# A change to a kernel

A Trainium2 kernel in raw Bass. Each change is traced through the code before it is run; then its result is given, and at the end why.

## The inputs

The reference program's inputs, by name, type and shape:

~~~text
L0_attn_x: float32 [8, 256, 128]
L0_attn_W_in: float32 [256, 128]
L0_attn_W_conv: float32 [128, 1, 4]
L0_attn_b_conv: float32 [128]
L0_attn_W_xproj: float32 [32, 128]
L0_attn_W_dt: float32 [128, 128]
L0_attn_b_dt: float32 [128]
L0_attn_A_log: float32 [128, 16]
L0_attn_ln_gamma: float32 [128]
L0_attn_ln_beta: float32 [128]
L0_attn_W_out: float32 [128, 128]
L0_attn_b_out: float32 [128]
L0_ffn_gate_w: float32 [8, 128]
L0_ffn_gate_up_w: float32 [8, 1024, 128]
L0_ffn_down_w: float32 [8, 128, 512]
~~~

## The kernel

This version passes the check below. Parts that the changes do not touch are left out, as marked.

~~~python
from contextlib import ExitStack
import concourse.bass as bass
from concourse import mybir
ALU = mybir.AluOpType
ACT = mybir.ActivationFunctionType
AX = mybir.AxisListType
F32 = mybir.dt.float32
F32R = mybir.dt.float32r
BF16 = mybir.dt.bfloat16
I32 = mybir.dt.int32
I16 = mybir.dt.int16
U32 = mybir.dt.uint32
P = 128
B, L, D = 8, 256, 128
T = B * L
C = T // P
GROUPS, GC = 4, C // 4
GT = GC * P
E, F, TOPK = 8, 512, 2
# ... lines 20 to 30 stand in the diff
TAPS = 4
PAD = TAPS
# ... lines 33 to 38 left out
Y_AFTER = 3
Y_BANK = (0, 1, 7, 6)
# ... lines 41 to 54 stand in the diff
K_BLOCK = K_TILE + C
K_P = K_BLOCK + J
K_SEL = K_P + 1
K_COLS = K_SEL + 2 * N
V_BCONV, V_BDT, V_GAMMA, V_BETA, V_CONV = 0, 1, 2, 3, 4
V_ALOG = V_CONV + TAPS
V_COLS = V_ALOG + N
M_INX, M_INZ, M_DT, M_OUT, M_BOUT, M_BC = 0, D, 2 * D, 3 * D, 4 * D, 5 * D
# ... lines 63 to 81 stand in the diff
            return ctx.enter_context(nc.sbuf_tensor(name, shape, dt))
        def sem(name):
            return ctx.enter_context(nc.semaphore(name))
        xn_dram = [nc.dram_tensor(f"xn_rows_{l}", (T, D), F32).ap() for l in range(2)]
        y_dram = [nc.dram_tensor(f"expert_rows_{l}", (TOPK * T, D), F32).ap() for l in range(2)]
        ps = ctx.enter_context(nc.psum_tensor("ps", [P, 8, 512], F32))
        consts = sb("consts", [P, K_COLS])
        vectors = sb("vectors", [P, V_COLS])
        mats = sb("mats", [P, M_COLS])
        ident = consts[:, K_IDENT:K_IDENT + P]
        tri_b = sb("tri_b", [P, P], BF16)
# ... lines 93 to 102 stand in the diff
        conv_w = sb("conv_w", [P, TAPS, P])
        out_g = sb("out_g", [P, P])
        out_w = sb("out_w", [P, P])
        out_c = sb("out_c", [P, P])
        beta_b = sb("beta_b", [P, P])
# ... lines 108 to 126 left out
        ldiff = sb("ldiff", [P, C])
        e2 = sb("e2", [P, C])
# ... lines 129 to 134 left out
        slot = sb("slot", [P, C, E])
# ... lines 136 to 151 left out
        le_end = sb("le_end", [P, NT, E])
# ... lines 153 to 173 stand in the diff
        soft = shared[:, 0:4 * GT]
        c_row = shared[:, 4 * GT:8 * GT].rearrange("p (r t) -> p r t", r=4)
        bc = sb("bc", [P, T], BF16)
        bc_rest = hidden[0:2 * 2 * N, 2, :]
# ... lines 178 to 188 stand in the diff
        xnT_padded = sem("xnT_padded")
        var_ready, rstd_ready, shift_ready = sem("var_ready"), sem("rstd_ready"), sem("shift_ready")
        xn_ready, xn_last_ready = sem("xn_ready"), sem("xn_last_ready")
        xn_turned, xnT_ready = sem("xn_turned"), sem("xnT_ready")
        xn_stored = [sem(f"xn_stored_{g}") for g in range(GROUPS)]
        lgT_ready, lgT_copied = sem("lgT_ready"), sem("lgT_copied")
        logits_ready, ldiff_ready, e2_ready = sem("logits_ready"), sem("ldiff_ready"), sem("e2_ready")
        picked_ready, prefix_ready = sem("picked_ready"), sem("prefix_ready")
        onehot_ready, onehot_used = sem("onehot_ready"), sem("onehot_used")
        index_ready = sem("index_ready")
        gathered = [sem(f"gathered_{r}") for r in range(RING)]
        scattered = [sem(f"scattered_{r}") for r in range(RING)]
# ... lines 201 to 208 stand in the diff
        xz_done, silu_done, gate_ready = sem("xz_done"), sem("silu_done"), sem("gate_ready")
        proj_done, abs_done, exp_done, log_done = sem("proj_done"), sem("abs_done"), sem("exp_done"), sem("log_done")
        pos_done = sem("pos_done")
        dg_ready, bc_hi_done, bc_rest_done, bc_mid_done, bc_ready = (
            sem("dg_ready"), sem("bc_hi_done"), sem("bc_rest_done"), sem("bc_mid_done"), sem("bc_ready"))
        cb_added, decay_padded, delta_ready = sem("cb_added"), sem("decay_padded"), sem("delta_ready")
        pool_delta_ready, pool_dg_ready = sem("pool_delta_ready"), sem("pool_dg_ready")
        b_spread, c_spread, c_copied, decay_ready = sem("b_spread"), sem("c_spread"), sem("c_copied"), sem("decay_ready")
        bx_ready, h_ready, hc_ready, hc_summed = sem("bx_ready"), sem("h_ready"), sem("hc_ready"), sem("hc_summed")
        yT_ready, y_turned, out_done, out_added = sem("yT_ready"), sem("y_turned"), sem("out_done"), sem("out_added")
        out_scaled_s = sem("out_scaled")
        yvar_ready, yrstd_ready = sem("yvar_ready"), sem("yrstd_ready")
        stored = sem("stored")
# ... lines 222 to 225 left out
        def y_bank(q):
            if isinstance(q, int):
                return ps[:, 7 - q % 2, :]
# ... lines 229 to 247 stand in the diff
            for g in range(GROUPS):
                sp.dma_start(x[:, grp(g), :], x_in[:, grp(g), :]).then_inc(x_loaded[g], 16)
                if g == 0:
# ... lines 251 to 258 stand in the diff
                for g in range(GROUPS):
# ... lines 260 to 275 stand in the diff
            for g in range(GROUPS):
                sp.wait_ge(x_moved, GROUPS + g + 1)
                sp.dma_start(out[:, grp(g), :], x[:, grp(g), :]).then_inc(stored, 16)
            sp.wait_ge(stored, 16 * GROUPS)
        @block.gpsimd
        def _(pool):
# ... lines 282 to 289 left out
            pool.memset(xnT[:, :, 0:PAD], 0.0).then_inc(xnT_padded, 1)
# ... lines 291 to 299 left out
            def ffn(l):
                t0 = l * NT
                def get(t):
                    r = t % RING
                    if t >= RING:
                        pool.wait_ge(x_turned, t0 + t - RING + 1)
                    pool.indirect_dma_start(
                        out=xg[:, r, :], out_offset=None, in_=xn_dram[l],
                        in_offset=bass.IndirectOffsetOnAxis(ap=get_i[:, t:t + 1].bitcast(U32), axis=0),
                        bounds_check=T - 1, oob_is_err=False).then_inc(gathered[r], 16)
                def put(t):
                    pool.wait_ge(y_ready, t0 + t + 1)
                    pool.indirect_dma_start(
                        out=y_dram[l], in_=ysb[:, t % RING, :], in_offset=None,
                        out_offset=bass.IndirectOffsetOnAxis(ap=put_i[:, t:t + 1].bitcast(U32), axis=0),
                        bounds_check=TOPK * T - 1, oob_is_err=False).then_inc(scattered[t % RING], 16)
                pool.wait_ge(index_ready, l + 1)
                for g in range(GROUPS):
# ... lines 318 to 330 stand in the diff
                                   spread(half_w[:, 1, grp(g)], 2, [P, GC, D]), ALU.mult).then_inc(y_scaled[1], 1)
            def mamba():
# ... lines 333 to 340 left out
                pool.wait_ge(setup_copied, 3)
                pool.wait_ge(xn_ready, 2 * GROUPS)
                pool.tensor_tensor(x[:], x[:], spread(out_c[:], 1, [P, C, D]), ALU.add).then_inc(cb_added, 1)
                pool.wait_ge(cb_added, 1)
                for q in range(DVE_DELTAS, GROUPS):
                    cols = slice(q * GT, (q + 1) * GT)
# ... lines 347 to 351 left out
                    pool.tensor_tensor(gate[:, cols], gate[:, cols], delta[:, cols], ALU.mult).then_inc(pool_dg_ready, 1)
                    pool.wait_ge(pool_dg_ready, q - DVE_DELTAS + 1)
                def step(k, n, ring_new):
                    pool.wait_ge(h_ready, k + 1)
                    pool.wait_ge(c_copied, k + 1)
                    if not ring_new:
                        pool.wait_ge(hc_summed, k - 3)
                    pool.tensor_tensor(hc[:, n % 4, :], hs[:, n % 4, :], c_row[:, n % 4, :],
                                       ALU.mult).then_inc(hc_ready, 1)
                for n in range(N):
                    step(n, n, n < 4)
# ... lines 363 to 372 stand in the diff
                rsqrt_y(g)
# ... lines 374 to 379 left out
        def _(act):
# ... lines 381 to 392 left out
            def copy_logits(g):
# ... lines 394 to 396 left out
                nc.scalar.copy(lgT[:, g % 2, :], ps[0:E, LGT_BANK, :]).then_inc(lgT_copied, 1)
# ... lines 398 to 404 left out
            def scale_experts(l, g):
# ... lines 406 to 408 left out
                                             scale=half_w[:, 0, g * GC + c:g * GC + c + 1])
# ... lines 410 to 461 stand in the diff
                    if q >= 2:
# ... lines 463 to 465 left out
                def split_bc(q):
                    cols = slice(q * GT, (q + 1) * GT)
                    act.wait_ge(proj_done, q + 1)
                    if q < GROUPS - 1:
                        nc.scalar.copy(bc[0:BCR, cols], ps[0:BCR, BC_BANK[q], :]).then_inc(bc_hi_done, 1)
                    nc.scalar.activation(soft[:, cols], ps[:, DT_BANK[q], :], ACT.Abs,
                                         bias=vectors[:, V_BDT:V_BDT + 1]).then_inc(abs_done, 1)
                    if q < GROUPS - 1:
                        act.wait_ge(bc_rest_done, q + 1)
                        nc.scalar.copy(bc[0:2 * 2 * N, cols], bc_rest).then_inc(bc_mid_done, 1)
                def exp_minus(cols, groups):
                    act.wait_ge(abs_done, groups)
                    nc.scalar.activation(soft[:, cols], soft[:, cols], ACT.Exp, scale=-1.0).then_inc(exp_done, 1)
# ... lines 479 to 496 left out
                for q in range(GROUPS):
                    cols = slice(q * GT, (q + 1) * GT)
# ... lines 499 to 503 left out
                def copy_c(k, n, first, ring_new):
# ... lines 505 to 509 left out
                    nc.scalar.copy(c_row[:, n % 4, :], ps[:, 2 + n % 2, :]).then_inc(c_copied, 1)
# ... lines 511 to 523 left out
                for n in range(N):
# ... lines 525 to 546 stand in the diff
                scale_output(g)
            for g in range(ACT_GROUPS):
                normalise(g)
            for g in range(GROUPS):
                copy_turned(2, g)
# ... lines 552 to 557 stand in the diff
        @block.tensor
        def _(pe):
            def keep_clock(n, bank=SPARE_BANK):
                for _ in range(n):
                    pe.matmul(ps[:, bank, :], ones_b[:], spread(ones_b[:], 1, [P, F // P, P]), start=True, stop=True)
            def turn_group(s, g):
                wait_normalised(pe, s, g)
                if g >= 2:
                    pe.wait_ge(xnT_ready, s * GROUPS + g - 1)
# ... lines 567 to 579 stand in the diff
                    at = 2 * g + c // 2, PAD + (c % 2) * P
                    m = pe.matmul(ps[:, LOGITS_BANK[g], (g * GC + c) * E:(g * GC + c + 1) * E],
                                  xnT[:, at[0], at[1]:at[1] + P], mats[:, M_GATE:M_GATE + E],
# ... lines 583 to 590 left out
            def logits_back(g):
                pe.wait_ge(lgT_copied, g + 1)
                for c in range(GC):
# ... lines 594 to 600 stand in the diff
                pe.matmul(ps[:, 3, 0:w], tri_b[:], flat, start=True, stop=False)
# ... lines 602 to 607 stand in the diff
                        j = g * JP + i
# ... lines 609 to 681 stand in the diff
                        pe.wait_ge(gate_ready, q - 1)
                    pe.wait_ge(xnT_ready, GROUPS + q + 1)
                    for k in range(TAPS):
                        start = PAD - TAPS + 1 + k
# ... lines 686 to 689 left out
                def through_w_dt(q):
                    cols = slice(q * GT, (q + 1) * GT)
# ... lines 692 to 769 left out
                for j in range(GROUPS + 2):
                    if j < GROUPS:
                        turn_group(2, j)
                    if 1 <= j < GROUPS + 1:
# ... lines 774 to 780 stand in the diff
                if g < GROUPS:
                    turn_group(0, g)
# ... lines 783 to 798 stand in the diff
            order = [0]
# ... lines 800 to 803 left out
            def statistics(rows, g, ready_sem, var=var_e):
# ... lines 805 to 810 left out
                dve.tensor_scalar(var[:, grp(g)], mv[:, grp(g), 1], EPS, None, ALU.add).then_inc(ready_sem, 1)
# ... lines 812 to 825 left out
            def route(l):
# ... lines 827 to 874 left out
                                      ALU.is_equal).then_inc(onehot_ready, 1)
# ... lines 876 to 882 stand in the diff
                dve.tensor_scalar(half_w[:, 0], den[:], 0.5, None, ALU.mult)
                chain(dve.tensor_tensor(half_w[:, 1], den[:], e2[:], ALU.mult))
                chain(dve.tensor_scalar(half_w[:, 1], half_w[:, 1], 0.5, None, ALU.mult))
                dve.wait_ge(onehot_used, (l + 1) * GROUPS)
                chain(dve.tensor_copy(ids[:], ps[:, 4, 0:NT]))
                chain(dve.scalar_tensor_tensor(out=put_f[:], in0=ids[:], scalar=float(P), in1=ps[:, 4, NT:2 * NT],
                                               op0=ALU.mult, op1=ALU.add))
                chain(dve.tensor_scalar(put_i[:], put_f[:], float((J + 1) * P), None, ALU.add))
# ... lines 891 to 934 stand in the diff
                    i = dve.tensor_tensor(x[:, grp(g), :], x[:, grp(g), :], ybuf[g][:, k], ALU.add)
# ... lines 936 to 939 left out
            def mamba():
                def gate_product(q):
                    dve.wait_ge(silu_done, q + 1)
                    dve.tensor_tensor(gate[:, q * GT:(q + 1) * GT], ps[:, Z_BANK + q % 2, :], silu[:, q % 2, :],
                                      ALU.mult).then_inc(gate_ready, 1)
                def split_bc(q):
                    cols = slice(q * GT, (q + 1) * GT)
# ... lines 947 to 985 left out
                def add_delta(q):
                    cols = slice(q * GT, (q + 1) * GT)
                    dve.wait_ge(log_done, q + 1)
                    dve.tensor_tensor(delta[:, cols], delta[:, cols], soft[:, cols], ALU.add).then_inc(delta_ready, 1)
                def gate_delta(q):
                    cols = slice(q * GT, (q + 1) * GT)
# ... lines 992 to 1060 left out
            dve.wait_ge(consts_in_s, 16)
# ... lines 1062 to 1068 left out
            normalise(0, GROUPS - 1)
# ... lines 1070 to 1089 stand in the diff
            ffn(1)
            for g in range(GROUPS):
                add_experts(1, g)
_INS = ["x_rows", "experts", "consts", "vectors", "mats"]
# ... lines 1094 to 1132 left out
~~~

## The check

Each version is built for the chip and then run in the instruction-level simulator with its race detector on. The run must end, and the outputs must be finite and agree with the reference within bounds. A version can fail by a data race, a semaphore race, a deadlock, NaN or inf, wrong values, a read of memory that it has not written, or a refusal by the build. The simulator fills memory that was never written with NaN and refuses most reads of bytes that still belong to an earlier tile.

## Change 1, to the kernel above

~~~diff
--- before.py
+++ after.py
@@ -20,11 +20,15 @@
 FC = F // P
 J = TOPK * C
 NT = (T * TOPK - E) // P + E
-RING = 3
+RING = 6
 UNROLL = 6
 HEAD = 8
 LOOPS = (NT - 1 - HEAD) // UNROLL
+TURN_AHEAD, TURN_H_AFTER, DOWN_AFTER = 2, 1, 2
+PUT_AFTER = RING + TURN_AHEAD + DOWN_AFTER
+PER_SLOT = tuple(len(range(r, NT, RING)) for r in range(RING))
 HALVES = slice(0, F // 2), slice(F // 2, F)
+GATE_AND_UP = slice(0, F), slice(F, 2 * F)
 GU = 2 * F
 WCOLS = GU + FC * D
 N = 16
@@ -41,14 +45,13 @@
 TURN_BANK = (0, 0, 0)
 LGT_BANK = 7
 LOGITS_BANK = (2, 2, 4, 4)
-ARRIVALS = 4
-DVE_EXPERTS = (0, 2, 7)
-POOL_EXPERTS = tuple(e for e in range(E) if e not in DVE_EXPERTS)
+EARLY_EXPERTS = 5
 ACT_GROUPS = 2
 DVE_DELTAS = 3
-H_BANK = (3, 6, 7)
-RESULT_BANK = (4, 5)
-SPARE_BANK = 5
+X_BANK, GATE_BANK, UP_BANK, HT_BANK, RESULT_BANK = 0, (1, 3), (2, 6), 7, (4, 5)
+SETUP_BANK = 3, 1, 7
+SPLIT_BANK = 5, 6
+SPARE_BANK = 1
 B_LAG, C_LAG = 5, 4
 K_IOTA, K_TRI, K_CENTRE, K_IDENT = 0, P, 2 * P, 3 * P
 K_TILE = 4 * P
@@ -63,19 +66,19 @@
 M_GATE = M_BC + BCR
 M_COLS = M_GATE + E
 assert GU == 2 * FC * D
-assert HEAD + LOOPS * UNROLL == NT - 1 and UNROLL % RING == 0 and UNROLL % 2 == 0
+assert HEAD + LOOPS * UNROLL == NT - 1 and UNROLL % RING == 0 and UNROLL % 6 == 0
 def past(value):
     return not isinstance(value, int) or value > 0
 def tile_steps(engine, step):
-    def peeled(i):
-        step(i, i % RING, i % 2, lambda k: (i + k) // RING)
-    for i in range(1, HEAD):
-        peeled(i)
+    for i in range(HEAD):
+        step(i, i % UNROLL, lambda k: (i + k) // RING)
     with engine.Fori(0, LOOPS) as m:
         for u in range(UNROLL):
-            step(m * UNROLL + (HEAD + u), (HEAD + u) % RING, (HEAD + u) % 2,
+            step(m * UNROLL + (HEAD + u), (HEAD + u) % UNROLL,
                  lambda k: m * (UNROLL // RING) + (HEAD + u + k) // RING)
-    peeled(NT - 1)
+    step(NT - 1, (NT - 1) % UNROLL, lambda k: (NT - 1 + k) // RING)
+def within(t):
+    return not isinstance(t, int) or t < NT
 def macaron_block(nc, x_in, experts_in, consts_in, vectors_in, mats_in, out):
     with ExitStack() as ctx:
         def sb(name, shape, dt=F32):
@@ -93,10 +96,11 @@
         ones_b = sb("ones_b", [P, P], BF16)
         sel_b = sb("sel_b", [P, 2 * N], BF16)
         ones_f = sb("ones_f", [P, E])
-        staging = sb("staging", [P, 2, WCOLS])
         w_hi = sb("w_hi", [P, E, GU], F32R)
         w_lo = sb("w_lo", [P, E, GU], F32R)
-        w_down = sb("w_down", [P, E, FC, 2, D], F32R)
+        w_down = sb("w_down", [P, E, FC * D])
+        minus_ident = sb("minus_ident", [P, P], F32R)
+        ring_space = sb("ring_space", [P, 6 * GT])
         neg_half = sb("neg_half", [P, C])
         table_use = sb("table_use", [P, 4])
         conv_rows = sb("conv_rows", [P, TAPS, P])
@@ -153,21 +157,16 @@
         exp_f = sb("exp_f", [P, NT])
         weights_i = sb("weights_i", [P, NT], I32)
         xg = sb("xg", [P, RING, D])
-        xT_hi = sb("xT_hi", [P, RING, P], F32R)
-        xT_lo = sb("xT_lo", [P, RING, P], F32R)
-        hidden = sb("hidden", [P, WCOLS // F, F])
-        gelu, hact = hidden[:, 0, :], hidden[:, 1, :]
-        hT_hi = sb("hT_hi", [P, RING, F], F32R)
-        hT_lo = sb("hT_lo", [P, RING, F], F32R)
+        xT_hi = sb("xT_hi", [P, 3, P], F32R)
+        xT_lo = sb("xT_lo", [P, 3, P], F32R)
+        hidden = sb("hidden", [P, 4, F])
+        gelu, hact = hidden[:, 0:2], hidden[:, 2:4]
+        hT = sb("hT", [P, 3, F])
         ysb = sb("ysb", [P, RING, D])
         ids = sb("ids", [P, NT])
         gate = sb("gate", [P, T])
-        ring_space = staging[:].rearrange("p a b -> p (a b)")
-        ya = ring_space[:, 0:2 * D].rearrange("p (h d) -> p h d", h=2)
         ybuf = [rows.rearrange("p (k c d) -> p k c d", k=TOPK, c=GC) for rows in
                 [ring_space[:, i * TOPK * GT:(i + 1) * TOPK * GT] for i in range(3)] + [gate[:, 0:TOPK * GT]]]
-        arrival = [staging[:, 0, :], staging[:, 1, :], gate[:, 0:WCOLS],
-                   hidden[:].rearrange("p r f -> p (r f)")]
         delta = xn[:].rearrange("p c d -> p (c d)")
         hc = shared[:, 0:4 * GT].rearrange("p (r t) -> p r t", r=4)
         silu = shared[:, 4 * GT:6 * GT].rearrange("p (r t) -> p r t", r=2)
@@ -178,11 +177,12 @@
         rings = ring_space[:, 0:6 * GT].rearrange("p (r t) -> p r t", r=6)
         lgT = shared[0:E, 4 * GT:6 * GT].rearrange("p (r t) -> p r t", r=2)
         out_scaled = shared[:, 0:4 * GT].rearrange("p (q t) -> p q t", q=GROUPS)
-        bx, hs = [rings[:, 0], rings[:, 1], gelu, hact], rings[:, 2:6]
+        bx, hs = [rings[:, 0], rings[:, 1], gelu[:, 0], gelu[:, 1]], rings[:, 2:6]
         consts_in_s, vectors_in_s, mats_in_s = sem("consts_loaded"), sem("vectors_loaded"), sem("mats_loaded")
         x_loaded = [sem(f"x_loaded_{g}") for g in range(GROUPS)]
-        w_loaded = [sem(f"w_loaded_{i}") for i in range(ARRIVALS)]
-        w_hi_done, w_lo_by_dve, w_lo_by_pool = sem("w_hi_done"), sem("w_lo_by_dve"), sem("w_lo_by_pool")
+        w_loaded, down_loaded = [sem(f"w_loaded_{e}") for e in range(E)], sem("down_loaded")
+        w_hi_done, w_rest_made, w_lo_done = sem("w_hi_done"), sem("w_rest_made"), sem("w_lo_done")
+        minus_ident_ready = sem("minus_ident_ready")
         dve_order, act_order, pool_order = sem("dve_order"), sem("act_order"), sem("pool_order")
         consts_ready = sem("consts_ready")
         setup_mm, setup_copied = sem("setup_mm"), sem("setup_copied")
@@ -201,8 +201,8 @@
         x_turned, xT_hi_done, xT_ready = sem("x_turned"), sem("xT_hi_done"), sem("xT_ready")
         gate_done, gelu_done = sem("gate_done"), sem("gelu_done")
         up_done, hact_done = sem("up_done"), sem("hact_done")
-        h_turned, hT_hi_done, hT_ready = sem("h_turned"), sem("hT_hi_done"), sem("hT_ready")
-        down_done, ya_done, y_ready = sem("down_done"), sem("ya_done"), sem("y_ready")
+        h_turned, hT_ready = sem("h_turned"), sem("hT_ready")
+        down_done, y_ready = sem("down_done"), sem("y_ready")
         y_loaded = [sem(f"y_loaded_{g}") for g in range(GROUPS)]
         y_scaled = [sem("y_scaled_by_act"), sem("y_scaled_by_pool")]
         x_moved = sem("x_moved")
@@ -229,19 +229,11 @@
             return ps[:, bass.ds(q + 5, 1), :].rearrange("p o t -> p (o t)")
         def grp(g):
             return slice(g * GC, (g + 1) * GC)
-        def result(half, cols):
-            return ps[:, RESULT_BANK[half], cols]
         def wait_normalised(engine, s, g):
             if s == 2 and g >= ACT_GROUPS:
                 engine.wait_ge(xn_last_ready, g - ACT_GROUPS + 1)
             else:
                 engine.wait_ge(xn_ready, s * GROUPS + g + 1)
-        def w_rest(engine, e, done):
-            engine.wait_ge(w_hi_done, e + 1)
-            come = arrival[e % ARRIVALS]
-            engine.tensor_tensor(w_lo[:, e, :], come[:, 0:GU], w_hi[:, e, :].bitcast(F32), ALU.subtract)
-            engine.tensor_tensor(w_down[:, e, :, 1, :], come[:, GU:WCOLS].rearrange("p (f d) -> p f d", f=FC),
-                                 w_down[:, e, :, 0, :].bitcast(F32), ALU.subtract).then_inc(done, 1)
         block = ctx.enter_context(nc.Block())
         @block.sync
         def _(sp):
@@ -251,8 +243,8 @@
                     sp.dma_start(consts[:], consts_in).then_inc(consts_in_s, 16)
             sp.dma_start(mats[:], mats_in).then_inc(mats_in_s, 16)
             sp.dma_start(vectors[:], vectors_in).then_inc(vectors_in_s, 16)
-            for e in range(ARRIVALS):
-                sp.dma_start(arrival[e], experts_in[:, e, :]).then_inc(w_loaded[e], 16)
+            for e in range(EARLY_EXPERTS):
+                sp.dma_start(w_lo[:, e, :].bitcast(F32), experts_in[:, e, 0:GU]).then_inc(w_loaded[e], 16)
             for l in range(2):
                 rows = xn_dram[l].rearrange("(c p) d -> p c d", p=P)
                 y_rows = y_dram[l].rearrange("(k c p) d -> p k c d", k=TOPK, p=P)
@@ -260,16 +252,11 @@
                     wait_normalised(sp, 2 * l, g)
                     sp.dma_start(rows[:, grp(g), :], xn[:, grp(g), :]).then_inc(xn_stored[g], 16)
                 if l == 0:
-                    for e in range(ARRIVALS, E):
-                        before = e - ARRIVALS
-                        sp.wait_ge(w_hi_done, before + 1)
-                        if before in DVE_EXPERTS:
-                            sp.wait_ge(w_lo_by_dve, DVE_EXPERTS.index(before) + 1)
-                        else:
-                            sp.wait_ge(w_lo_by_pool, POOL_EXPERTS.index(before) + 1)
-                        sp.dma_start(arrival[e % ARRIVALS], experts_in[:, e, :]).then_inc(w_loaded[e % ARRIVALS], 16)
+                    for e in range(EARLY_EXPERTS, E):
+                        sp.dma_start(w_lo[:, e, :].bitcast(F32), experts_in[:, e, 0:GU]).then_inc(w_loaded[e], 16)
+                    sp.dma_start(w_down[:], experts_in[:, :, GU:WCOLS]).then_inc(down_loaded, 16)
                 for r in range(RING):
-                    sp.wait_ge(scattered[r], 16 * (l + 1) * (NT // RING))
+                    sp.wait_ge(scattered[r], 16 * (l + 1) * PER_SLOT[r])
                 for g in range(GROUPS):
                     for k in range(TOPK):
                         sp.dma_start(ybuf[g][:, k], y_rows[:, k, grp(g), :]).then_inc(y_loaded[g], 16)
@@ -318,13 +305,11 @@
                     pool.wait_ge(xn_stored[g], 16 * (l + 1))
                 for t in range(RING):
                     get(t)
-                for t in range(RING, NT + RING):
+                for t in range(RING, NT + PUT_AFTER):
                     if t < NT:
                         get(t)
-                    if t >= 2 * RING:
-                        put(t - 2 * RING)
-                for t in range(NT - RING, NT):
-                    put(t)
+                    if t >= PUT_AFTER:
+                        put(t - PUT_AFTER)
             def scale_experts(l, g):
                 pool.wait_ge(y_loaded[g], 16 * TOPK * (l + 1))
                 pool.tensor_tensor(ybuf[g][:, 1], ybuf[g][:, 1],
@@ -363,10 +348,10 @@
                 with pool.Fori(1, GROUPS) as q:
                     for n in range(N):
                         step(q * N + n, n, False)
+            pool.wait_ge(consts_in_s, 16)
+            pool.tensor_scalar(minus_ident[:], ident, -1.0, None, ALU.mult).then_inc(minus_ident_ready, 1)
             for g in range(GROUPS):
                 rsqrt(0, g)
-            for e in POOL_EXPERTS:
-                w_rest(pool, e, w_lo_by_pool)
             ffn(0)
             mamba()
             for g in range(GROUPS):
@@ -410,52 +395,39 @@
                 i.then_inc(y_scaled[0], 1)
             def load_table(function, i):
                 nc.scalar.activation(table_use[:, i:i + 1], consts[:, 0:1], function)
-            def split_weights(e):
-                act.wait_ge(w_loaded[e % ARRIVALS], 16 * (e // ARRIVALS + 1))
-                come = arrival[e % ARRIVALS]
-                nc.scalar.copy(w_hi[:, e, :], come[:, 0:GU])
-                nc.scalar.copy(w_down[:, e, :, 0, :], come[:, GU:WCOLS].rearrange("p (f d) -> p f d", f=FC)
-                               ).then_inc(w_hi_done, 1)
+            def second_weight(l):
+                act.wait_ge(ldiff_ready, l + 1)
+                nc.scalar.activation(e2[:], ldiff[:], ACT.Exp).then_inc(e2_ready, 1)
             def ffn(l):
                 t0 = l * NT
-                act.wait_ge(ldiff_ready, l + 1)
-                nc.scalar.activation(e2[:], ldiff[:], ACT.Exp).then_inc(e2_ready, 1)
-                load_table(ACT.Gelu, 2 + l)
-                def x_hi(t, r):
+                def x_hi(t, slot):
                     act.wait_ge(x_turned, t0 + t + 1)
-                    if past(t0 + t - RING + 1):
-                        act.wait_ge(up_done, t0 + t - RING + 1)
-                    nc.scalar.copy(xT_hi[:, r, :], ps[:, 0, 0:P]).then_inc(xT_hi_done, 1)
-                def act_gelu(t):
+                    if past(t0 + t - 2):
+                        act.wait_ge(up_done, t0 + t - 2)
+                    nc.scalar.copy(xT_hi[:, slot % 3, :], ps[:, X_BANK, 0:P]).then_inc(xT_hi_done, 1)
+                def act_gelu(t, slot):
                     act.wait_ge(gate_done, t0 + t + 1)
-                    if past(t0 + t):
-                        act.wait_ge(hact_done, 2 * (t0 + t))
+                    if past(t0 + t - 1):
+                        act.wait_ge(hact_done, 2 * (t0 + t - 1))
                     for half in HALVES:
-                        nc.scalar.activation(gelu[:, half], ps[:, 1, half], ACT.Gelu).then_inc(gelu_done, 1)
-                def h_hi(t, r):
+                        nc.scalar.activation(gelu[:, slot % 2, half], ps[:, GATE_BANK[slot % 2], half], ACT.Gelu
+                                             ).then_inc(gelu_done, 1)
+                def hT_copy(t, slot):
                     act.wait_ge(h_turned, t0 + t + 1)
-                    if past(t0 + t - RING + 1):
-                        act.wait_ge(down_done, t0 + t - RING + 1)
-                    nc.scalar.copy(hT_hi[:, r, :], ps[:, H_BANK[r], :]).then_inc(hT_hi_done, 1)
-                def y_first(t, half):
-                    act.wait_ge(down_done, t0 + t + 1)
-                    if past(t0 + t - 1):
-                        act.wait_ge(y_ready, t0 + t - 1)
-                    nc.scalar.copy(ya[:, half], result(half, slice(0, D))).then_inc(ya_done, 1)
-                def step(i, r, half, rounds):
-                    if not (isinstance(i, int) and i == NT - 1):
-                        x_hi(i + 1, (r + 1) % RING)
-                    act_gelu(i)
-                    h_hi(i - 1, (r - 1) % RING)
-                    if not (isinstance(i, int) and i == 1):
-                        y_first(i - 2, half)
-                x_hi(0, 0)
-                act_gelu(0)
-                x_hi(1, 1)
+                    if past(t0 + t - 2):
+                        act.wait_ge(down_done, t0 + t - 2)
+                    nc.scalar.copy(hT[:, slot % 3, :], ps[:, HT_BANK, :]).then_inc(hT_ready, 1)
+                def step(i, slot, rounds):
+                    act_gelu(i, slot)
+                    if past(i - TURN_H_AFTER + 1):
+                        hT_copy(i - TURN_H_AFTER, slot - TURN_H_AFTER)
+                    if within(i + TURN_AHEAD):
+                        x_hi(i + TURN_AHEAD, slot + TURN_AHEAD)
+                for t in range(TURN_AHEAD):
+                    x_hi(t, t)
                 tile_steps(act, step)
-                h_hi(NT - 1, (NT - 1) % RING)
-                y_first(NT - 2, (NT - 2) % 2)
-                y_first(NT - 1, (NT - 1) % 2)
+                for t in range(NT - TURN_H_AFTER, NT):
+                    hT_copy(t, t % UNROLL)
             def mamba():
                 def input_silu(q):
                     act.wait_ge(xz_done, q + 1)
@@ -525,22 +497,34 @@
                     copy_c((GROUPS - 1) * N + n, n, False, False)
                     if n + 1 < N:
                         decay(GROUPS - 1, n + 1)
+            def hi_part(e):
+                act.wait_ge(w_loaded[e], 16)
+                nc.scalar.copy(w_hi[:, e, :], w_lo[:, e, :].bitcast(F32)).then_inc(w_hi_done, 1)
+            def lo_part(e):
+                for i, half in enumerate(GATE_AND_UP):
+                    act.wait_ge(w_rest_made, 2 * e + i + 1)
+                    nc.scalar.copy(w_lo[:, e, half], ps[:, SPLIT_BANK[i], :]).then_inc(w_lo_done, 1)
             for g in range(GROUPS):
                 copy_turned(0, g)
-                if g:
-                    split_weights(g - 1)
-            for e in range(GROUPS - 1, E):
-                split_weights(e)
-            act.wait_ge(setup_mm, 1)
-            nc.scalar.copy(conv_w[:].rearrange("p a b -> p (a b)"), ps[:, 5, :]).then_inc(setup_copied, 1)
-            act.wait_ge(setup_mm, 2)
-            nc.scalar.copy(out_w[:], ps[:, 6, 0:P]).then_inc(setup_copied, 1)
+            for e in range(E):
+                hi_part(e)
+                if e:
+                    lo_part(e - 1)
+                if e == E - 2:
+                    second_weight(0)
+            lo_part(E - 1)
+            act.wait_ge(vectors_in_s, 16)
             nc.scalar.activation(neg_a[:], vectors[:, V_ALOG:V_ALOG + N], ACT.Exp).then_inc(act_order, 1)
             order[0] += 1
             act.wait_ge(act_order, order[0])
             nc.scalar.mul(neg_a[:], neg_a[:], -1.0).then_inc(act_order, 1)
             order[0] += 1
             act.wait_ge(act_order, order[0])
+            load_table(ACT.Gelu, 2)
+            act.wait_ge(setup_mm, 1)
+            nc.scalar.copy(conv_w[:].rearrange("p a b -> p (a b)"), ps[:, SETUP_BANK[0], :]).then_inc(setup_copied, 1)
+            act.wait_ge(setup_mm, 2)
+            nc.scalar.copy(out_w[:], ps[:, SETUP_BANK[1], 0:P]).then_inc(setup_copied, 1)
             ffn(0)
             mamba()
             for g in range(GROUPS):
@@ -552,6 +536,8 @@
                 if g:
                     copy_logits(g - 1)
             copy_logits(GROUPS - 1)
+            second_weight(1)
+            load_table(ACT.Gelu, 3)
             ffn(1)
             for g in range(GROUPS):
                 scale_experts(1, g)
@@ -567,13 +553,17 @@
                 for c in range(GC):
                     t = pe.transpose(ps[:, TURN_BANK[s] + g % 2, c * P:(c + 1) * P], xn[:, g * GC + c, :], ident)
                 t.then_inc(xn_turned, 1)
-            gu_hi, gu_lo = (w[:].rearrange("p e w -> p (e w)") for w in (w_hi, w_lo))
-            dn_hi_lo = w_down[:].rearrange("p e f s d -> p (e f s d)")
-            def split_product(acc, x_hi, x_lo, first, expert):
-                cols = bass.ds(expert, F)
-                pe.matmul(acc, x_hi, gu_hi[:, first:][:, cols], start=True, stop=False)
-                pe.matmul(acc, x_hi, gu_lo[:, first:][:, cols], start=False, stop=False)
-                return pe.matmul(acc, x_lo, gu_hi[:, first:][:, cols], start=False, stop=True)
+            flat_hi, flat_lo, flat_down = (w[:].rearrange("p e w -> p (e w)") for w in (w_hi, w_lo, w_down))
+            def split_weights(e):
+                pe.wait_ge(w_hi_done, e + 1)
+                if e == 0:
+                    pe.wait_ge(minus_ident_ready, 1)
+                for i, half in enumerate(GATE_AND_UP):
+                    if e:
+                        pe.wait_ge(w_lo_done, 2 * (e - 1) + i + 1)
+                    pe.matmul(ps[:, SPLIT_BANK[i], :], ident, w_lo[:, e, half].bitcast(F32), start=True, stop=False)
+                    pe.matmul(ps[:, SPLIT_BANK[i], :], minus_ident[:], w_hi[:, e, half],
+                              start=False, stop=True).then_inc(w_rest_made, 1)
             def logits(g):
                 pe.wait_ge(xnT_ready, g + 1)
                 for c in range(GC):
@@ -594,7 +584,7 @@
                     m = pe.transpose(ps[:, LOGITS_BANK[g], (g * GC + c) * E:(g * GC + c + 1) * E],
                                      lgT[:, g % 2, c * P:(c + 1) * P], ident[0:E, 0:E])
                 m.then_inc(logits_ready, 1)
-            def route(l):
+            def prefix(l):
                 pe.wait_ge(picked_ready, l + 1)
                 flat = picked[:].rearrange("p c e -> p (c e)")
                 w = (C + 1) * E
@@ -602,6 +592,7 @@
                 for s in range(1, C + 1):
                     m = pe.matmul(ps[:, 3, s * E:w], ones_b[:], flat[:, 0:w - s * E], start=False, stop=(s == C))
                 m.then_inc(prefix_ready, 1)
+            def onehot(l):
                 for g in range(GROUPS):
                     pe.wait_ge(onehot_ready, l * GROUPS + g + 1)
                     for i in range(JP):
@@ -609,73 +600,82 @@
                         m = pe.matmul(ps[:, 4, 0:2 * NT], in_row[:, g % 2, :, i],
                                       ids_rhs[:, :, g, :, i], start=(j == 0), stop=(j == J - 1))
                     m.then_inc(onehot_used, 1)
+            def setup():
+                pe.wait_ge(consts_ready, 1)
+                for k in range(TAPS):
+                    m = pe.transpose(ps[:, SETUP_BANK[0], k * P:(k + 1) * P], conv_rows[:, k, :], ident)
+                m.then_inc(setup_mm, 1)
+                pe.matmul(ps[:, SETUP_BANK[1], 0:P], consts[:, K_CENTRE:K_CENTRE + P], out_g[:],
+                          start=True, stop=True).then_inc(setup_mm, 1)
+                pe.matmul(ps[:, SETUP_BANK[2], 0:P], beta_b[:], mats[:, M_OUT:M_OUT + D],
+                          start=True, stop=True).then_inc(setup_mm, 1)
             def ffn(l):
                 t0 = l * NT
-                def turn_x(t, r, n):
-                    pe.wait_ge(gathered[r], (l * (NT // RING) + n + 1) * 16)
+                def turn_x(t, slot, n):
+                    r = slot % RING
+                    pe.wait_ge(gathered[r], (l * PER_SLOT[r] + n + 1) * 16)
                     if past(t0 + t):
                         pe.wait_ge(xT_ready, t0 + t)
-                    pe.transpose(ps[:, 0, 0:P], xg[:, r, :], ident).then_inc(x_turned, 1)
-                def gate_p(t, r, expert):
+                    pe.transpose(ps[:, X_BANK, 0:P], xg[:, r, :], ident).then_inc(x_turned, 1)
+                def split_product(acc, slot, expert, first):
+                    hi, lo = (w[:, bass.ds(expert + first, F)] for w in (flat_hi, flat_lo))
+                    pe.matmul(acc, xT_hi[:, slot % 3, :], hi, start=True, stop=False)
+                    pe.matmul(acc, xT_hi[:, slot % 3, :], lo, start=False, stop=False)
+                    return pe.matmul(acc, xT_lo[:, slot % 3, :], hi, start=False, stop=True)
+                def gate_up(t, slot):
+                    expert = weights_at(slot, GU)
                     pe.wait_ge(xT_ready, t0 + t + 1)
+                    if past(t0 + t - 1):
+                        pe.wait_ge(gelu_done, 2 * (t0 + t - 1))
+                    split_product(ps[:, GATE_BANK[slot % 2], :], slot, expert, 0).then_inc(gate_done, 1)
+                    if past(t0 + t - 1):
+                        pe.wait_ge(hact_done, 2 * (t0 + t - 1))
+                    split_product(ps[:, UP_BANK[slot % 2], :], slot, expert, F).then_inc(up_done, 1)
+                def turn_h(t, slot):
                     if past(t0 + t):
-                        pe.wait_ge(gelu_done, 2 * (t0 + t))
-                    split_product(ps[:, 1, :], xT_hi[:, r, :], xT_lo[:, r, :], 0, expert).then_inc(gate_done, 1)
-                def up_p(t, r, expert):
-                    if past(t0 + t):
-                        pe.wait_ge(hact_done, 2 * (t0 + t))
-                    split_product(ps[:, 2, :], xT_hi[:, r, :], xT_lo[:, r, :], F, expert).then_inc(up_done, 1)
-                def turn_h(t, r):
-                    if past(t0 + t - RING + 1):
-                        pe.wait_ge(hT_ready, t0 + t - RING + 1)
+                        pe.wait_ge(hT_ready, t0 + t)
                     for f in range(FC):
                         if f % 2 == 0:
                             pe.wait_ge(hact_done, 2 * (t0 + t) + f // 2 + 1)
-                        m = pe.transpose(ps[:, H_BANK[r], f * P:(f + 1) * P], hact[:, f * P:(f + 1) * P], ident)
+                        m = pe.transpose(ps[:, HT_BANK, f * P:(f + 1) * P], hact[:, slot % 2, f * P:(f + 1) * P], ident)
                     m.then_inc(h_turned, 1)
-                def down_p(t, r, half):
-                    expert = weights_at(r)
+                def down(t, slot):
+                    expert = weights_at(slot, FC * D)
                     pe.wait_ge(hT_ready, t0 + t + 1)
                     if past(t0 + t - 1):
                         pe.wait_ge(y_ready, t0 + t - 1)
                     for f in range(FC):
-                        w = dn_hi_lo[:, 2 * f * D:]
-                        pe.matmul(result(half, slice(0, 2 * D)), hT_hi[:, r, f * P:(f + 1) * P], w[:, bass.ds(expert, 2 * D)],
-                                  start=(f == 0), stop=False, skip_group_check=True)
-                        m = pe.matmul(result(half, slice(0, D)), hT_lo[:, r, f * P:(f + 1) * P], w[:, bass.ds(expert, D)],
-                                      start=False, stop=(f == FC - 1), skip_group_check=True)
+                        m = pe.matmul(ps[:, RESULT_BANK[slot % 2], 0:D], hT[:, slot % 3, f * P:(f + 1) * P],
+                                      flat_down[:, bass.ds(expert + f * D, D)], start=(f == 0), stop=(f == FC - 1))
                     m.then_inc(down_done, 1)
-                def read_expert(t, r):
-                    pe.reg_load(weights_reg[r], weights_i[0:1, bass.ds(t, 1)])
-                def weights_at(r):
-                    return pe.snap(weights_reg[r], min_val=0, max_val=(E - 1) * GU)
+                def read_expert(t, slot):
+                    pe.reg_load(weights_reg[slot % UNROLL], weights_i[0:1, bass.ds(t, 1)])
+                def weights_at(slot, width):
+                    return pe.snap(weights_reg[slot % UNROLL], min_val=0, max_val=E - 1) * width
                 pe.wait_ge(index_ready, l + 1)
                 keep_clock(6)
-                pe.wait_ge(w_lo_by_dve, len(DVE_EXPERTS))
-                pe.wait_ge(w_lo_by_pool, len(POOL_EXPERTS))
+                if l == 0:
+                    setup()
                 read_expert(0, 0)
-                read_expert(1, 1)
-                turn_x(0, 0, 0)
-                first = weights_at(0)
-                gate_p(0, 0, first)
-                up_p(0, 0, first)
-                turn_x(1, 1, 0)
-                def step(i, r, half, rounds):
-                    after = (r + 1) % RING
-                    expert = weights_at(r)
-                    if not (isinstance(i, int) and i == NT - 1):
-                        turn_x(i + 1, after, rounds(1))
-                    gate_p(i, r, expert)
-                    turn_h(i - 1, (r - 1) % RING)
-                    up_p(i, r, expert)
-                    if not (isinstance(i, int) and i == 1):
-                        down_p(i - 2, (r - 2) % RING, half)
-                    if not (isinstance(i, int) and i == NT - 1):
-                        read_expert(i + 1, after)
+                for t in range(TURN_AHEAD):
+                    turn_x(t, t, 0)
+                pe.wait_ge(w_lo_done, 2 * E)
+                pe.wait_ge(down_loaded, 16)
+                def step(i, slot, rounds):
+                    if within(i + 1):
+                        read_expert(i + 1, slot + 1)
+                    gate_up(i, slot)
+                    if past(i - TURN_H_AFTER + 1):
+                        turn_h(i - TURN_H_AFTER, slot - TURN_H_AFTER)
+                    if within(i + TURN_AHEAD):
+                        turn_x(i + TURN_AHEAD, slot + TURN_AHEAD, rounds(TURN_AHEAD))
+                    if past(i - DOWN_AFTER + 1):
+                        down(i - DOWN_AFTER, slot - DOWN_AFTER)
                 tile_steps(pe, step)
-                turn_h(NT - 1, (NT - 1) % RING)
-                down_p(NT - 2, (NT - 2) % RING, (NT - 2) % 2)
-                down_p(NT - 1, (NT - 1) % RING, (NT - 1) % 2)
+                for t in range(NT - TURN_H_AFTER, NT):
+                    turn_h(t, t % UNROLL)
+                for t in range(NT - DOWN_AFTER, NT):
+                    down(t, t % UNROLL)
             def mamba():
                 def through_w_in(q):
                     if q >= 2:
@@ -774,7 +774,7 @@
                         logits_turned(j - 1)
                     if j >= 2:
                         logits_back(j - 2)
-            weights_reg = [pe.alloc_register(f"weights_{r}") for r in range(RING)]
+            weights_reg = [pe.alloc_register(f"weights_{r}") for r in range(UNROLL)]
             pe.wait_ge(consts_in_s, 16)
             pe.wait_ge(xnT_padded, 1)
             for g in range(GROUPS + 1):
@@ -783,16 +783,18 @@
                 if g:
                     pe.wait_ge(mats_in_s, 16)
                     logits(g - 1)
-            pe.wait_ge(consts_ready, 1)
-            for k in range(TAPS):
-                m = pe.transpose(ps[:, 5, k * P:(k + 1) * P], conv_rows[:, k, :], ident)
-            m.then_inc(setup_mm, 1)
-            pe.matmul(ps[:, 6, 0:P], consts[:, K_CENTRE:K_CENTRE + P], out_g[:], start=True, stop=True).then_inc(setup_mm, 1)
-            pe.matmul(ps[:, 7, 0:P], beta_b[:], mats[:, M_OUT:M_OUT + D], start=True, stop=True).then_inc(setup_mm, 1)
-            route(0)
+            for e in range(3):
+                split_weights(e)
+            prefix(0)
+            for e in range(3, 5):
+                split_weights(e)
+            onehot(0)
+            for e in range(5, E):
+                split_weights(e)
             ffn(0)
             mamba()
-            route(1)
+            prefix(1)
+            onehot(1)
             ffn(1)
         @block.vector
         def _(dve):
@@ -876,7 +878,7 @@
                 chain(dve.tensor_tensor(le_end[:], spread(consts[:, K_IOTA:K_IOTA + NT], 2, [P, NT, E]),
                                         spread(tile_end[:], 1, [P, NT, E]), ALU.is_ge))
                 chain(dve.tensor_reduce(exp_f[:], le_end[:], AX.X, ALU.add))
-                dve.tensor_scalar(weights_i[:], exp_f[:], float(E - 1), float(GU), ALU.min, ALU.mult)
+                dve.tensor_scalar(weights_i[:], exp_f[:], float(E - 1), None, ALU.min)
                 dve.wait_ge(e2_ready, l + 1)
                 chain(dve.tensor_scalar(den[:], e2[:], 1.0, None, ALU.add))
                 chain(dve.reciprocal(den[:], den[:]))
@@ -891,44 +893,37 @@
                 dve.tensor_scalar(get_i[:], put_i[:], T - 1, None, ALU.bitwise_and).then_inc(index_ready, 1)
             def ffn(l):
                 t0 = l * NT
-                def x_lo(t, r):
+                def x_lo(t, slot):
                     dve.wait_ge(xT_hi_done, t0 + t + 1)
-                    if past(t0 + t - RING + 1):
-                        dve.wait_ge(up_done, t0 + t - RING + 1)
-                    dve.tensor_tensor(xT_lo[:, r, :], ps[:, 0, 0:P], xT_hi[:, r, :].bitcast(F32),
+                    if past(t0 + t - 2):
+                        dve.wait_ge(up_done, t0 + t - 2)
+                    dve.tensor_tensor(xT_lo[:, slot % 3, :], ps[:, X_BANK, 0:P], xT_hi[:, slot % 3, :].bitcast(F32),
                                       ALU.subtract).then_inc(xT_ready, 1)
-                def h_act(t):
+                def h_act(t, slot):
                     dve.wait_ge(up_done, t0 + t + 1)
-                    if past(t0 + t):
-                        dve.wait_ge(h_turned, t0 + t)
+                    if past(t0 + t - 1):
+                        dve.wait_ge(h_turned, t0 + t - 1)
                     for i, half in enumerate(HALVES):
                         dve.wait_ge(gelu_done, 2 * (t0 + t) + i + 1)
-                        dve.tensor_tensor(hact[:, half], ps[:, 2, half], gelu[:, half], ALU.mult).then_inc(hact_done, 1)
-                def h_lo(t, r):
-                    dve.wait_ge(hT_hi_done, t0 + t + 1)
-                    if past(t0 + t - RING + 1):
-                        dve.wait_ge(down_done, t0 + t - RING + 1)
-                    dve.tensor_tensor(hT_lo[:, r, :], ps[:, H_BANK[r], :], hT_hi[:, r, :].bitcast(F32),
-                                      ALU.subtract).then_inc(hT_ready, 1)
-                def y_sum(t, r, half, n):
-                    dve.wait_ge(ya_done, t0 + t + 1)
-                    if past(l * (NT // RING) + n):
-                        dve.wait_ge(scattered[r], (l * (NT // RING) + n) * 16)
-                    dve.tensor_tensor(ysb[:, r, :], result(half, slice(D, 2 * D)), ya[:, half], ALU.add).then_inc(y_ready, 1)
-                def step(i, r, half, rounds):
-                    if not (isinstance(i, int) and i == NT - 1):
-                        x_lo(i + 1, (r + 1) % RING)
-                    h_act(i)
-                    h_lo(i - 1, (r - 1) % RING)
-                    if not (isinstance(i, int) and i == 1):
-                        y_sum(i - 2, (r - 2) % RING, half, rounds(-2))
-                x_lo(0, 0)
-                h_act(0)
-                x_lo(1, 1)
+                        dve.tensor_tensor(hact[:, slot % 2, half], ps[:, UP_BANK[slot % 2], half], gelu[:, slot % 2, half],
+                                          ALU.mult).then_inc(hact_done, 1)
+                def y_copy(t, slot, n):
+                    r = slot % RING
+                    dve.wait_ge(down_done, t0 + t + 1)
+                    if past(l * PER_SLOT[r] + n):
+                        dve.wait_ge(scattered[r], (l * PER_SLOT[r] + n) * 16)
+                    dve.tensor_copy(ysb[:, r, :], ps[:, RESULT_BANK[slot % 2], 0:D]).then_inc(y_ready, 1)
+                def step(i, slot, rounds):
+                    h_act(i, slot)
+                    if within(i + TURN_AHEAD):
+                        x_lo(i + TURN_AHEAD, slot + TURN_AHEAD)
+                    if past(i - DOWN_AFTER + 1):
+                        y_copy(i - DOWN_AFTER, slot - DOWN_AFTER, rounds(-DOWN_AFTER))
+                for t in range(TURN_AHEAD):
+                    x_lo(t, t)
                 tile_steps(dve, step)
-                h_lo(NT - 1, (NT - 1) % RING)
-                y_sum(NT - 2, (NT - 2) % RING, (NT - 2) % 2, (NT - 2) // RING)
-                y_sum(NT - 1, (NT - 1) % RING, (NT - 1) % 2, (NT - 1) // RING)
+                for t in range(NT - DOWN_AFTER, NT):
+                    y_copy(t, t % UNROLL, t // RING)
             def add_experts(l, g):
                 for k in range(TOPK):
                     dve.wait_ge(y_scaled[k], l * GROUPS + g + 1)
@@ -1070,20 +1065,18 @@
             dve.tensor_copy(iota_x[:], spread(consts[:, K_IOTA:K_IOTA + P], 2, [P, P, JP]))
             dve.tensor_scalar(tile_x[:], spread(consts[:, K_IOTA:K_IOTA + NT], 2, [P, NT, JP]), float(P), None, ALU.mult)
             dve.tensor_copy(block_b[:], consts[:, K_BLOCK:K_BLOCK + J])
+            dve.wait_ge(xnT_padded, 1)
+            route(0)
             dve.wait_ge(mats_in_s, 16)
             dve.wait_ge(vectors_in_s, 16)
-            dve.wait_ge(xnT_padded, 1)
             for k in range(TAPS):
                 dve.tensor_scalar(conv_rows[:, k, :], mats[:, M_INX:M_INX + D], vectors[:, V_CONV + k:V_CONV + k + 1],
                                   None, ALU.mult)
             dve.tensor_scalar(out_g[:], mats[:, M_OUT:M_OUT + D], vectors[:, V_GAMMA:V_GAMMA + 1], None, ALU.mult)
             dve.tensor_copy(beta_b[:], vectors[:, V_BETA:V_BETA + 1].to_broadcast([P, P])).then_inc(consts_ready, 1)
-            for e in DVE_EXPERTS[:-1]:
-                w_rest(dve, e, w_lo_by_dve)
-            route(0)
-            w_rest(dve, DVE_EXPERTS[-1], w_lo_by_dve)
             dve.wait_ge(setup_mm, 3)
-            dve.tensor_tensor(out_c[:], ps[:, 7, 0:P], mats[:, M_BOUT:M_BOUT + D], ALU.add).then_inc(setup_copied, 1)
+            dve.tensor_tensor(out_c[:], ps[:, SETUP_BANK[2], 0:P], mats[:, M_BOUT:M_BOUT + D], ALU.add
+                              ).then_inc(setup_copied, 1)
             ffn(0)
             mamba()
             route(1)
~~~

### Trace

1. Hunks in order.
- Constants: RING 3→6. New TURN_AHEAD=2, TURN_H_AFTER=1, DOWN_AFTER=2, PUT_AFTER, PER_SLOT and GATE_AND_UP. Banks are renamed: X 0, GATE (1,3), UP (2,6), HT 7, RESULT (4,5), SETUP (3,1,7), SPLIT (5,6), SPARE 1.
- `tile_steps`: the head runs from 0, then a `Fori`, then tile NT-1. `within` is new.
- Buffers: `staging` and `arrival` go. `ring_space` and `minus_ident` are new. `w_down` becomes one F32 copy, `hidden` has 4 rows, `hT` has 3 slots, `xg` and `ysb` have 6.
- Semaphores: `w_loaded` per expert, `down_loaded`, `w_rest_made`, `w_lo_done`, `minus_ident_ready`. The `ya_done` and `hT_hi_done` semaphores go.
- SP: weights land in `w_lo`. Scatter counts use PER_SLOT.
- Pool: puts lag gets by PUT_AFTER, and Pool makes `minus_ident`.
- ACT, PE, DVE: ffn pipelines are rewritten with lookahead 2. The weight split uses PE. Setup moves into ffn(0), and `route` is divided on PE.

2. Numbers. T=2048, so NT = (4096-8)//128 + 8 = 31+8 = 39, tiles 0..38. LOOPS = (39-1-8)//6 = 5. HEAD + 5*6 = 38 = NT-1, so the asserts hold. PUT_AFTER = 10. PER_SLOT is 7 for slots 0, 1, 2 (last tiles 36, 37, 38) and 6 for slots 3, 4, 5 (slot 3: 3, 9, 15, 21, 27, 33). The sum is 39.

3. Space. `staging` (2*1536*4 = 12288 B) is replaced by `ring_space` of 12288 B. `w_down` falls by 16384 B and hT by 6144 B. `hidden` grows 2048, `xg` and `ysb` 1536 each, `minus_ident` 512. The total shrinks.

4. Weight split. SP loads `w_lo[:, e, :]`. `hi_part` waits `w_loaded[e]` and copies to `w_hi`. PE waits `w_hi_done` e+1 and accumulates ident·w - ident·w_hi in bank 5 or 6. Could ACT overwrite `w_lo` while PE reads it? `lo_part` waits `w_rest_made` 2e+i+1, attached to the second matmul, and PE matmuls complete in program order. Could PE reuse bank 5 too early? For e≥1 it waits `w_lo_done` 2(e-1)+i+1. Closed.

5. Startup cycle. ACT reaches `second_weight(0)` after `lo_part(5)`, which needs PE split 5, which follows `onehot(0)`. Does DVE raise `onehot_ready` only after `e2_ready`? The printed order puts `then_inc(onehot_ready, 1)` before `dve.wait_ge(e2_ready, l + 1)`, so ACT can proceed. `prefix(0)` follows splits 0..2, which need only early experts. Closed on the printed lines; the rest of `route` is left out.

6. Setup banks 3, 1, 7. ACT copies banks 3 and 1 before its ffn, and DVE reads bank 7 before its ffn. PE writes bank 1 again in `gate_up(0)`, after `xT_ready` 1, which follows `x_hi(0)` on ACT's strict FIFO and `x_lo(0)` on DVE; bank 3 is first rewritten at tile 1 and bank 7 by `turn_h(0)`. Closed.

7. Rings in ffn. Gate bank t%2: PE waits `gelu_done` 2(t-1), tiles up to t-2 done. Gelu rows: ACT waits `hact_done` 2(t-1). Up bank: the same count. xT slot t%3: `up_done` t-2, tile t-3 finished. hT slot: `down_done` t-2. Bank 7: `hT_ready` t. hact row: `h_turned` t-1. Result bank: `y_ready` t-1. All match their depth. Since 6 is divisible by 2 and 3, slots keep phase in the loop, and negative slots such as -1 give 2 mod 3 and 1 mod 2, right for tile i-1.

8. Pool order. At t, `get(t)` needs `x_turned` t-5, then `put(t-10)` needs `y_ready` t-9. Tile t-10's down runs at PE step t-8, after `turn_x(t-6)`, whose gather was issued earlier. `y_copy(u)` waits for the scatter of u-6, issued at Pool trip u+4, after a get that needs only `turn_x(u-2)`. No cycle. The last put, trip 48, is put(38).

9. First trips of `tile_steps`. i=0: `past(0)` is false, so no `turn_h`; `turn_x(2)` waits `gathered[2]` 16. i=1: `turn_h(0)`, `turn_x(3)`. i=2: `down(0)`. A middle trip, m=2, u=0: i=20, slot 2, `turn_x(22)`, slot 4, n = 2 + 10//6 = 3, wait 64: tiles 4, 10, 16, 22 are four gathers. Right.

10. Last trips. The old step looked ahead one tile, so the loop's last i=37 reached 38. The new step looks ahead two. Does `if within(i + TURN_AHEAD):` stop it? `within` is `not isinstance(t, int) or t < NT`. In the loop i is `m * UNROLL + (HEAD + u)`, built from the loop variable and not an int, so `within` is true in every trip. `Fori(1, GROUPS)` for groups 1..3 elsewhere shows the end is exclusive, so m runs 0..4. At m=4, u=5: i = 24+13 = 37, and `turn_x(39)` is emitted, although tile 39 does not exist.

11. Following `turn_x(39)` in ffn(0). slot = (13%6)+2 = 3, r=3, n = rounds(2) = 4 + 15//6 = 6. PE waits `pe.wait_ge(gathered[r], (l * PER_SLOT[r] + n + 1) * 16)`, that is 7*16 = 112. Pool's gets are `for t in range(RING)` and `if t < NT: get(t)`, six on slot 3: `gathered[3]` ends at 96. Could ffn(1)'s gathers supply the seventh? Pool reaches them only after finishing ffn(0), whose puts 37 and 38 need `y_ready` 38 and 39. `down(37)` and `down(38)` come after the stuck wait on PE, and `down(35)` too. Pool stalls at put(35), which waits `y_ready` 36. No increment remains.

12. Others at that moment: ACT in its trip for i=37 waits `x_turned` 40 in `x_hi(39)`, and DVE waits `xT_hi_done` 40 in `x_lo(39)`. All are behind PE. SP waits on `scattered`. Nothing advances.

13. Ranking. No earlier fault was found in the weight split, setup or rings; the fault in steps 10 and 11 is met on every schedule in the last loop trip of the first ffn. PE waits for 112 on a semaphore that stops at 96. The forecast is a deadlock.

Verdict before the run: it deadlocks (chance of passing: 3 in 100).

### Result

The version deadlocked.

~~~text
DeadlockException: Deadlock detected!
simulate(): machine quiescent with 5 timeline(s) still parked — deadlock:
  Core 0: PL waits for DVE, DVE waits for ACT, ACT waits for PE, PE waits for PL.
  The program has branches, so an instruction said to be still to come may never run.
  Core 0: PL is stuck at I-436 (RegisterMove, just before kernel.py:299): y_ready (Sem170) is 35 and must be >= 36. DVE I-5285 (TensorCopy, kernel.py:915) adds 1 on each pass of its loop, and DVE is stuck in that loop at I-5383; 23 more instructions would add to it.
  Core 0: DVE is stuck at I-5383 (EventSemaphore, just before kernel.py:900): xT_hi_done (Sem161) is 39 and must be >= 40. ACT I-1155 (TensorCopy, kernel.py:407) adds 1 on each pass of its loop, and ACT is stuck in that loop at I-1228; 21 more instructions would add to it.
  Core 0: ACT is stuck at I-1228 (EventSemaphore, just before kernel.py:407): x_turned (Sem160) is 39 and must be >= 40. PE I-2614 (Matmult, kernel.py:619) adds 1 on each pass of its loop, and PE is stuck in that loop at I-3032; 21 more instructions would add to it.
  Core 0: PE is stuck at I-3032 (RegisterAlu, just before kernel.py:619): gathered_3 (Sem151) is 96 and must be >= 112. PL I-679 (DMACopy, kernel.py:293) would add 16, but comes 125 instructions after I-436, where PL is stuck; 5 more instructions would add to it.
  ... the rest is left out
~~~

## Trying a fix

Steps 10 and 11 found it: `within` is true for the loop's last `i`, 37, so `turn_x(39)` waits for `gathered_3` 112 against 96. `x_turned` and `xT_hi_done` at 39, wanted at 40, and `y_ready` at 35, wanted at 36, follow. Tiles 37 and 38 must both be peeled.

~~~diff
--- before.py
+++ after.py
@@ -23,7 +23,7 @@
 RING = 6
 UNROLL = 6
-HEAD = 8
-LOOPS = (NT - 1 - HEAD) // UNROLL
+HEAD = 7
 TURN_AHEAD, TURN_H_AFTER, DOWN_AFTER = 2, 1, 2
+LOOPS = (NT - TURN_AHEAD - HEAD) // UNROLL
 PUT_AFTER = RING + TURN_AHEAD + DOWN_AFTER
 PER_SLOT = tuple(len(range(r, NT, RING)) for r in range(RING))
@@ -67,5 +67,5 @@
 M_COLS = M_GATE + E
 assert GU == 2 * FC * D
-assert HEAD + LOOPS * UNROLL == NT - 1 and UNROLL % RING == 0 and UNROLL % 6 == 0
+assert HEAD + LOOPS * UNROLL == NT - TURN_AHEAD and UNROLL % RING == 0 and UNROLL % 6 == 0
 def past(value):
     return not isinstance(value, int) or value > 0
@@ -77,5 +77,6 @@
             step(m * UNROLL + (HEAD + u), (HEAD + u) % UNROLL,
                  lambda k: m * (UNROLL // RING) + (HEAD + u + k) // RING)
-    step(NT - 1, (NT - 1) % UNROLL, lambda k: (NT - 1 + k) // RING)
+    for i in range(NT - TURN_AHEAD, NT):
+        step(i, i % UNROLL, lambda k: (i + k) // RING)
 def within(t):
     return not isinstance(t, int) or t < NT
~~~

The loop now covers tiles 7 to 36, five trips of six, and looks ahead no further than 38; tiles 37 and 38 have plain numbers, so `within` works on all three engines. Slots keep their phase. New is a wait for `scattered[5]` at 0 on the first trip of the first layer, which is harmless. The second ffn and the left-out `mamba` lines were never reached, so a hidden fault there is the main risk. Chance of passing: 81 in 100.

The patched version passed the check.

The pass confirms that peeling tiles 37 and 38 ends the deadlock and that the second ffn and `mamba` hide no further fault from this check; the patched version was not run on a chip. The patch cures the fault and gives up no lookahead, ring slot or part of the change. `past` likewise admits every loop index, so HEAD must stay at least DOWN_AFTER; 7 against 2 holds, though no assert says so.

## Why change 1 failed

A Python guard decides while the code is built, so it can drop a step with an int index but cannot drop one from a runtime loop's last trip alone. With no guard at run time, the loop must therefore end at least TURN_AHEAD tiles before NT. Before the change the lookahead was one tile and one tile was peeled, so the two agreed; the change raised the first and left the second. The code itself settles that a chip would hang too: the semaphore stops short of the count waited for (not run).

The trace in hindsight. Steps 10 and 11 decided it, and they hold: `within` cannot bound a loop index, and the loop looks ahead two tiles with one peeled. The first result settles that Pool, ACT and DVE stall where steps 11 and 12 placed them. Step 5 rested partly on left-out lines of `route`; the run got past it into the tile loop, and the patched version passed the check as a whole.

To carry over. When a software pipeline's lookahead grows, check that the runtime loop stops at least that many iterations before the end, or that a branch at run time guards the step on every engine, because a Python guard that tests `isinstance(t, int)` cannot bound a loop register.
